# A change to a kernel

A Trainium2 kernel in raw Bass. Each change is traced through the code before it is run; then its result is given, and at the end why.

## The inputs

From the reference program:

~~~python
kernel_name = 'mk_adaln_d1_jaxref_r4_884b7f'
~~~

The reference program's inputs, by name, type and shape:

~~~text
L0_attn_x: float32 [2, 1024, 512]
L0_attn_Wq: float32 [512, 2048]
L0_attn_Wk: float32 [512, 512]
L0_attn_Wv: float32 [512, 512]
L0_attn_Wo: float32 [2048, 512]
L0_ffn_w_gate_up: float32 [4096, 512]
L0_ffn_w_proj: float32 [512, 2048]
L0_c: float32 [2, 512]
L0_wmod: float32 [512, 3072]
~~~

## The kernel

This version passes the check below. Parts that the changes do not touch are left out, as marked.

~~~python
from contextlib import ExitStack
import concourse.bass as bass
import numpy as np
from concourse import mybir
ALU = mybir.AluOpType
ACT = mybir.ActivationFunctionType
AX = mybir.AxisListType
F32 = mybir.dt.float32
F32R = mybir.dt.float32r
BF16 = mybir.dt.bfloat16
P = 128
B, S, E = 2, 1024, 512
# ... lines 13 to 17 left out
CT = E // P
# ... lines 19 to 53 left out
class Vectors:
    def __init__(self, nc, ctx, p_32):
# ... lines 56 to 59 left out
        self.late = [flat[:, at:at + size].rearrange("p (k v e) -> p k v e", k=CT, v=2) for at in (0, 2 * GQ * 9 * P - size)]
# ... lines 61 to 68 left out
    def load_gates(self, sp, wmod):
        for v in range(2):
            sp.dma_start(self.late[1][:, :, v, :], mod_columns(wmod)[:, :, GATE[v], :]).then_inc(self.gate_in, 16)
# ... lines 72 to 80 left out
def split_weights(act, w_raw, w_hi, k_scaled, whi_ready, scaled, before=None):
# ... lines 82 to 87 left out
class LateRows:
    def __init__(self, nc, ctx):
# ... lines 90 to 94 left out
        self.link, self.var_ready, self.sqrt_done, self.xn_ready, self.tr_done, self.h_ready, self.split_done = [sem(n) for n in (
# ... lines 96 to 135 left out
def prologue(nc, ps, x, c, wmod, ident_in, ident, modT, hT_hi, hT_lo, vectors, late, load_first, load_tables, w_in, w_raw,
             w_hi, w_lo, k_scaled, whi_ready, w_ready):
    with ExitStack() as ctx:
# ... lines 139 to 152 left out
        tr_done, h_ready, split_done = late.tr_done, late.h_ready, late.split_done
        block = ctx.enter_context(nc.Block())
        @block.sync
        def _(sp):
# ... lines 157 to 159 left out
            def load_x(n, to):
                sp.dma_start(to, x[n * 512:(n + 1) * 512, :].rearrange("(t p) e -> p t e", p=P)).then_inc(late.x_in[n], 16)
# ... lines 162 to 167 left out
            load_x(2, late.xt[:, 0])
            for v, place in enumerate((SHIFT[1], SCALE[1])):
                sp.dma_start(vectors.late[0][:, :, v, :], wm_v[:, :, place, :]).then_inc(vectors.late_in, 16)
            load_x(3, late.xt[:, 1])
        @block.scalar
        def _(act):
# ... lines 174 to 178 left out
                act.activation(modT[:, v].rearrange("p k b -> p (k b)"), ps[:, MOD_BANK + v, 0:CT * B], ACT.Identity,
                               bias=float(v)).then_inc(modT_done, 1)
            def modulate(k):
                act.wait_ge(tr_done, k + 1)
                shift, scale = mod_of(modT, 0, k)
                act.activation(h32[:, k, :], ps[:, turned_bank(0, k), :], ACT.Identity, bias=shift, scale=scale)
                act.activation(hT_hi[:, k, cols_of(0)], ps[:, turned_bank(0, k), :], ACT.Identity, bias=shift, scale=scale).then_inc(h_ready, 1)
            act.wait_ge(c_in, 16)
            act.activation(cs_rows, c_rows, ACT.Silu).then_inc(silu_done, 1)
            late.root(act, 0)
            mod_row(0)
            mod_row(1)
            mod_vector(0)
            mod_vector(1)
            act.wait_ge(modT_done, 2)
            modulate(0)
            late.root(act, 1)
            for k in range(1, CT):
                modulate(k)
            act.wait_ge(w_in, 48)
            split_weights(act, w_raw, w_hi, k_scaled, whi_ready, 1)
        @block.vector
        def _(dve):
            def low(k):
                dve.wait_ge(h_ready, k + 1)
                dve.tensor_tensor(hT_lo[:, k, cols_of(0)], h32[:, k, :], hT_hi[:, k, cols_of(0)].bitcast(F32),
                                  ALU.subtract).then_inc(split_done, 1)
            dve.wait_ge(c_turned, 1)
            dve.tensor_copy(cs[:], ps[:, C_BANK, 0:B * CT]).then_inc(cs_ready, 1)
            for n in range(2):
                late.statistics(dve, n, xt[n])
                late.normalise(dve, n, xt[n], xn[n])
            for k in range(CT):
                low(k)
            dve.wait_ge(whi_ready, 1)
            dve.tensor_tensor(w_lo[:], w_raw[:], w_hi[:].bitcast(F32), ALU.subtract).then_inc(w_ready, 1)
        @block.tensor
        def _(pe):
            def transposes(n, k):
                if CT * n + k >= H_RING:
                    pe.wait_ge(h_ready, CT * n + k - H_RING + 1)
                late.turn(pe, n, k, ps[:, turned_bank(n, k), :], xn[n], ident)
            pe.wait_ge(id_in, 16)
            pe.wait_ge(silu_done, 1)
            pe.transpose(ps[:, C_BANK, 0:B * CT], cs_rows, ident[0:B * CT, 0:B * CT]).then_inc(c_turned, 1)
            pe.wait_ge(cs_ready, 1)
            for v in range(2):
                pe.wait_ge(wm_in[v], 16)
                vectors.product(pe, ps[0:B, MOD_BANK + v, :], wm, v).then_inc(mod_done, 1)
            transposes(0, 0)
            for v in range(2):
                pe.wait_ge(row_ready, v + 1)
                vectors.turn(pe, ps[:, MOD_BANK + v, :], m_rows[:, v, :], ident).then_inc(mod_turned, 1)
            for k in range(1, CT):
                transposes(0, k)
            for k in range(CT):
                transposes(1, k)
STEPS = 72
BIG = [7, 6, 5, 4]
TILES = [(p, i, j) for p in range(4) for i in (BIG[p], 7 - BIG[p]) for j in range(i + 1)]
NT = len(TILES)
PAIRS = 8
LAG = 2
P_RING = 3
S_BANK, T_BANK, O_BANK, X_BANK = 0, 4, 6, 7
ROWS = [(0, 0), (0, 1), (0, 2), (0, 3), (1, 0), (1, 1), (1, 2), (1, 3)]
ROW_AT = [0, 1, 3, 4, 5, 6, 6, 7]
ROW_BANK = [0, 2, 0, 2, 0, 1, 2, 3]
ROW_FREED = [3, 2, 2, 2, 2, 3, 3, 4]
RB = PAIRS * len(ROWS)
ROWS_BEFORE = 8
X_USES = [("kv", 1, 1, 1), ("v", 1, 0, 7), ("qx", 1, 0, 9), ("qx", 1, 1, 14), ("qy", 1, 0, 19), ("qy", 1, 1, 24),
          ("kv", 0, 0, 31), ("kv", 0, 1, 36), ("v", 0, 0, 42), ("qx", 0, 0, 44), ("qx", 0, 1, 49), ("qy", 0, 0, 54),
          ("qy", 0, 1, 59), ("kv", 1, 0, 68)]
X_HERE = 6
LAST_ROW = {("qx", 0): 39, ("qy", 0): 55, ("qx", 1): 7, ("qy", 1): 23}
X_BODY = len(X_USES)
DEN_COLS = 32
UNITS, UNIT_STEPS = 6, 12
UW = 512
# ... lines 259 to 266 stand in the diff
CONSTS_AT, KEYS_AT, QUERY_SWAP = 52, 12, 59
class Events:
    def __init__(self, sem, amounts, here):
        self.sem, self.per = sem, sum(amounts)
        self.upto = [sum(amounts[:n + 1]) for n in range(len(amounts))]
        self.early = self.per - sum(amounts[:here]) if here is not None else 0
    def await_(self, eng, g, n):
        n, more = n % len(self.upto), n // len(self.upto)
        value = g * self.per + (self.upto[n] + self.early + more * self.per)
        if not (isinstance(value, int) and value <= 0):
            eng.wait_ge(self.sem, value)
WN = GQ * D + 2 * D
def load_weights(sp, wq, wk, wv, w_raw, w_in, g):
    for w, at, n in ((wq, 0, GQ * D), (wk, GQ * D, D), (wv, GQ * D + D, D)):
        src = w.rearrange("(k p) (g n) -> g p k n", p=P, g=KVH)
        sp.dma_start(w_raw[:, :, at:at + n], src[bass.ds(g, 1)].rearrange("g p k n -> (g p) k n")).then_inc(w_in, 16)
def attention(nc, ps, wq, wk, wv, w_gu, w_p, consts_in, w_in, w_raw, cos, sin, mask, ident, hT_hi, hT_lo, ot_dram, rden_dram,
              tern_gu, tern_p, o_sb, o_out, load_first_weights,
              w_hi, w_lo, p_32, k_scaled, whi_ready, w_ready, vectors, late, modT, gates_dram, wmod, spare):
    with ExitStack() as ctx:
        sb = lambda n, s, d: ctx.enter_context(nc.sbuf_tensor(n, s, d))
        sem = lambda n: ctx.enter_context(nc.semaphore("b_" + n))
        q_hl = sb("q_hl", [P, GQ, S], F32R)
        p_hi = sb("p_hi", [P, P_RING, 512], F32R)
        p_lo = sb("p_lo", [P, P_RING, 512], F32R)
        v_hl, k_hh = [None, sb("v_hl1", [P, ST, P], F32R)], [None, sb("k_hh1", [P, S], F32R)]
        v_hl[0], k_hh[0] = sb("v_hl0", [P, ST, P], F32R), sb("k_hh0", [P, S], F32R)
        ident_b = sb("ident_b16", [P, P], BF16)
        mask_b = sb("mask_b16", [P, P], BF16)
        rot_c = sb("rot_c", [P, 2, 512], F32)
        rot_s = sb("rot_s", [P, 2, 512], F32)
        rot_x = sb("rot_x", [P, 2, 512], F32)
        k_l0 = sb("k_l0", [P, B, S], F32R)
        o_low = sb("o_low", [D, 2, 512], F32)
        rd_all = sb("rd_all", [D, 2, 512], F32)
        negm = sb("negm", [P, len(ROWS)], F32)
        den = sb("den", [P, 2, len(ROWS)], F32)
        rd = sb("rd_b", [P, 2, DEN_COLS], F32)
        rd_turned = sb("rd_turned", [P, 2, DEN_COLS], F32)
        wf = sb("wf", [P, UW], F32)
        w_abs = sb("w_abs", [P, UW], BF16)
        w_sign = sb("w_sign", [P, UW], BF16)
        w_hat = sb("w_hat", [P, UW], BF16)
        gsum = sb("gsum", [P, NG], F32)
        gscale = sb("gscale", [P, NG], BF16)
        above = sb("above", [P, NG], F32)
        consts_ready, pads_ready = [sem(n) for n in ("consts_ready", "pads_ready")]
        s_ready, max_ready, p_ready, t_ready, phi_ready, plo_ready, pv_done = [sem(n) for n in (
            "s_ready", "max_ready", "p_ready", "t_ready", "phi_ready", "plo_ready", "pv_done")]
        o_copied, o_added, o_scaled = sem("o_copied"), sem("o_added"), sem("o_scaled")
        o_shifted = [sem("o_shifted%d" % i) for i in range(2)]
        x_ready, x_used, vt_ready, khi_ready, k_ready, vhi_ready = [sem(n) for n in (
            "x_ready", "x_used", "vt_ready", "khi_ready", "k_ready", "vhi_ready")]
        swapped, rotated, qhi_ready, qlo_ready, q_placed = [[sem("%s%d" % (n, i)) for i in range(2)] for n in (
            "swapped", "rotated", "qhi_ready", "qlo_ready", "q_placed")]
        rd_ready, rd_flipped, rd_out = [sem(n) for n in ("rd_ready", "rd_flipped", "rd_out")]
        rd_in = [sem("rd_in%d" % i) for i in range(2)]
        wf_in, abs_ready, sign_ready, gsum_ready, gscale_ready, above_ready, picked, hat_ready, dif_ready, mag_ready, tern_ready, tern_out = [
            sem("t_" + n) for n in ("in", "abs", "sign", "gsum", "gscale", "above", "picked", "hat", "dif", "mag", "tern", "out")]
        block = ctx.enter_context(nc.Block())
        rows_s = Events(s_ready, [1] * RB, RB - ROWS_BEFORE)
        rows_m = Events(max_ready, [1] * RB, RB - ROWS_BEFORE)
        rows_p = Events(p_ready, [1] * RB, RB - ROWS_BEFORE)
        tiles_t, tiles_hi, tiles_lo, tiles_pv = [Events(s, [1] * STEPS, None) for s in (t_ready, phi_ready, plo_ready, pv_done)]
        blocks_o, blocks_a, blocks_s = [Events(s, [1] * (2 * PAIRS), None) for s in (o_copied, o_added, o_scaled)]
        blocks_shift, blocks_rd, blocks_out = [[Events(s, [16] * PAIRS, None) for s in pair] for pair in (o_shifted, rd_in, o_out)]
        uses_x, uses_done = [Events(s, [1] * X_BODY, X_HERE) for s in (x_ready, x_used)]
        KV = [n for n, x in enumerate(X_USES) if x[0] == "kv"]
        KV_HERE = len([n for n in KV if n < X_HERE])
        V = [n for n, x in enumerate(X_USES) if x[0] == "v"]
        V_HERE = len([n for n in V if n < X_HERE])
        kv_vt, kv_lo = [Events(s, [1] * len(KV), KV_HERE) for s in (vt_ready, k_ready)]
        kv_hi = Events(khi_ready, [2] * len(KV), KV_HERE)
        v_high = Events(vhi_ready, [1] * len(V), V_HERE)
        BUF = [[n for n, x in enumerate(X_USES) if x[0] != "v" and x[2] == buf] for buf in range(2)]
        BUF_HERE = [len([n for n in uses if n < X_HERE]) for uses in BUF]
        QBUF = [[n for n in uses if X_USES[n][0] != "kv"] for uses in BUF]
        QBUF_HERE = [len([n for n in uses if n < X_HERE]) for uses in QBUF]
        buf_swap = [Events(swapped[i], [32 if X_USES[n][0] == "kv" else 64 for n in BUF[i]], BUF_HERE[i]) for i in range(2)]
        buf_sum = [Events(rotated[i], [1] * len(BUF[i]), BUF_HERE[i]) for i in range(2)]
# ... lines 347 to 443 left out
        def late_h32(n, k):
            return spare[:, k // 2, k % 2, :] if n == 1 else late.h32[k // 2][:, k % 2, :]
        @block.sync
        def _(sp):
# ... lines 448 to 461 left out
            def place(g, n):
                kind, unit, hp, _ = X_USES[n]
                buf = buf_of(n)
                if g < 0 and kind == "qx":
                    sp.wait_ge(late.xn_ready, 3 + hp)
# ... lines 467 to 482 left out
            def step(body, T):
# ... lines 484 to 499 left out
                if body.before(T, GATE_LOAD):
                    sp.wait_ge(vectors.late_done, 2)
                    vectors.load_gates(sp, wmod)
                if body.before(T, GATE_STORE):
# ... lines 504 to 517 left out
        def _(pe):
# ... lines 519 to 522 left out
            def project(g, n, k):
                kind, unit, part, _ = X_USES[n]
                if k == 0:
                    if n == X_HERE:
                        splits_lo.await_(pe, g, 0)
                    if g < 0 and n == X_HERE + 1:
                        pe.wait_ge(late.split_done, 2 * CT)
                    if g < 0 and n == X_BODY - 1:
                        pe.wait_ge(late.split_done, NCH * CT)
                    await_x(g, n)
                at = GQ * D if kind == "kv" else part * P
                w = slice(at, at + P)
                hT = [h[:, k, unit * S:(unit + 1) * S] for h in (hT_hi, hT_lo)]
                if kind == "kv":
                    hi, lo = [h[:, kv_cols(part)] for h in hT]
                    out = ps[:, X_BANK, :]
                else:
                    hi, lo = [quarters(h, kind) for h in hT]
                    out = ps[:, X_BANK, :].rearrange("p (q c) -> p q c", q=2)
                pe.matmul(out, w_hi[:, k, w], hi, start=(k == 0), stop=False)
                pe.matmul(out, w_lo[:, k, w], hi, start=False, stop=False)
                i = pe.matmul(out, w_hi[:, k, w], lo, start=False, stop=(k == CT - 1))
                if k == CT - 1:
                    i.then_inc(x_ready, 1)
            def turn_values(g, n):
                for t in range(ST):
                    i = pe.transpose(ps[:, X_BANK, t * D:(t + 1) * D], rot_c[D:P, t // 4, t % 4 * P:t % 4 * P + P],
                                     ident[D:P, D:P])
                i.then_inc(x_ready, 1)
            def scores(g, r):
                unit, _, i, h, _, k = row_of(r)
                first = (r // 8 + 1) % 4
                if g < 0 and r == RB - 8:
                    pe.wait_ge(late.h_ready, NCH * CT)
                    pe.wait_ge(consts_ready, 2)
                    pe.wait_ge(pads_ready, 1)
                if k == 0 and first == 0:
                    for n in ([7, 9, 10] if unit == 0 else [0, 2, 3]):
                        if X_USES[n][0] == "kv":
                            kv_lo.await_(pe, g, KV.index(n))
                            kv_hi.await_(pe, g, KV.index(n))
                        else:
                            q_place[buf_of(n)].await_(pe, g, QBUF[buf_of(n)].index(n))
                if k == 0 and first == 2:
                    for n in ([11, 12] if unit == 0 else [4, 5]):
                        buf = buf_of(n)
                        q_place[buf].await_(pe, g, QBUF[buf].index(n) - (len(QBUF[buf]) if unit == 0 else 0))
                rows_p.await_(pe, g, r - ROW_FREED[k])
                nk = (i + 1) * P
                q = q_hl[:, h, i * P:(i + 1) * P]
                for k0 in range(0, nk, 512):
                    n = min(512, nk - k0)
                    bank = S_BANK + ROW_BANK[k] + k0 // 512
                    pe.matmul(ps[:, bank, 0:n], q, k_hh[unit][:, k0:k0 + n], start=True, stop=False)
                    ins = pe.matmul(ps[:, bank, 0:n], q, k_l0[:, unit, k0:k0 + n], start=False, stop=(k0 + n < nk))
                pe.matmul(ps[:, bank, n - P:n], mask_b[:], ident_b[:], start=False, stop=True).then_inc(s_ready, 1)
            def turn(g, T):
                unit, parity, i, j, column, block_ = tile_of(T)
                if g == 0 and T == 0:
                    pe.wait_ge(vectors.gate_copied, 1)
                if j == 0:
                    rows_p.await_(pe, g, 8 * (T // 9) - 8 + (3 if i >= 4 else 7))
                tiles_lo.await_(pe, g, T - 2)
                for h in range(GQ):
                    ins = pe.transpose(ps[:, T_BANK + T % 2, h * P:(h + 1) * P],
                                       p_32[:, parity, h, column * P:(column + 1) * P], ident[:])
                ins.then_inc(t_ready, 1)
            def values(g, T):
                unit, parity, i, j, column, block_ = tile_of(T)
                if g == 0 and T == 0:
                    pe.wait_ge(vectors.modT_late, 2)
                if T % NT == 0:
                    n = V[1] if unit == 0 else V[0]
                    uses_done.await_(pe, g, n - (X_BODY if unit == 0 else 0))
                if j == 0:
                    blocks_o.await_(pe, g, block_ - 1)
                tiles_lo.await_(pe, g, T)
                pe.matmul(ps[:, O_BANK, :], v_hl[unit][:, j, :], p_hi[:, T % P_RING, :], start=(j == 0), stop=False)
                pe.matmul(ps[:, O_BANK, :], v_hl[unit][:, j, :], p_lo[:, T % P_RING, :], start=False,
                          stop=(j == i)).then_inc(pv_done, 1)
            def late_turns(n):
                for k in range(CT):
                    if k == 0 or n == 3:
                        pe.wait_ge(late.h_ready, 2 * CT + (k + 1 if n == 3 else 0))
                    late.turn(pe, n, k, ps[:, turned_bank(n, k), :], late.xn, ident)
# ... lines 608 to 613 stand in the diff
                vectors.product(pe, ps[0:B, T_BANK + v % 2, :], vectors.late[v // 2], v % 2).then_inc(vectors.late_done, 1)
            def step(body, T):
                for n in (2, 3):
                    if body.before(T, ROWS_TURN[n - 2]):
                        late_turns(n)
                for v in range(4):
                    if body.before(T, LATE_AT[v]):
                        late_product(v)
                if body.before(T, LATE_TURN):
                    for v in range(2):
                        pe.wait_ge(vectors.late_rows, v + 1)
                        vectors.turn(pe, ps[:, O_BANK, v * CT * B:(v + 1) * CT * B], rd_all[0:B, v, :], ident).then_inc(vectors.late_turned, 1)
                for g, n, _ in body.uses(T, 0, kinds=("v",)):
                    await_x(g, n)
                for g, t in body.tile(T, 0):
                    turn(g, t)
                for g, t in body.tile(T, LAG):
                    values(g, t)
                for g, n, k in body.uses(T, 1, CT - 1, kinds=("kv", "qx", "qy")):
                    project(g, n, k + 1)
                for g, n, _ in body.uses(T, 0, kinds=("v",)):
                    turn_values(g, n)
                for g, r in body.rows(T, 0):
                    scores(g, r)
                for g, n, k in body.uses(T, 0, kinds=("kv", "qx", "qy")):
                    project(g, n, 0)
            bodies(pe, step)
        @block.scalar
        def _(act):
            gu_g = w_gu.rearrange("(g u p) d -> g u p d", g=KVH, p=P)
            wp_g = w_p.rearrange("(u r p) (g h) -> g u p r h", u=2, p=P, g=KVH)
            tern_gu_g = tern_gu.rearrange("(g u p) d -> g u p d", g=KVH, p=P)
            tern_p_g = tern_p.rearrange("(u r p) (g h) -> g u p r h", u=2, p=P, g=KVH)
            def shift(g, n):
                blocks_o.await_(act, g, n)
                act.dma_start(o_low[:, n % 2, :], o_sb[D:P, n % 2, :]).then_inc(o_shifted[n % 2], 16)
            def store_unit(g, u):
                to = unit_of(g, u, tern_gu_g, tern_p_g)
                units_tern.await_(act, g, u)
                act.dma_start(to, unit_tile(u, w_hat)).then_inc(tern_out, 16)
            def high(g, T):
                tiles_t.await_(act, g, T)
                tiles_pv.await_(act, g, T - P_RING)
                act.copy(p_hi[:, T % P_RING, :], ps[:, T_BANK + T % 2, :]).then_inc(phi_ready, 1)
            def copy_out(g, n):
                pair, small = divmod(n, 2)
                if g == 0 and n == 0:
                    act.wait_ge(vectors.gates_out, 16 * 2 * NCH)
                tiles_pv.await_(act, g, 9 * pair + (8 if small else BIG[pair % 4]))
                blocks_out[n % 2].await_(act, g, n // 2 - 1)
                act.copy(o_sb[:, n % 2, :], ps[:, O_BANK, :]).then_inc(o_copied, 1)
            def exponentials(g, r):
                unit, parity, i, h, column, k = row_of(r)
                rows_m.await_(act, g, r)
                nk = (i + 1) * P
                s = ps[:, S_BANK:S_BANK + 4, :].rearrange("p b c -> p (b c)")[:, ROW_BANK[k] * 512:ROW_BANK[k] * 512 + nk]
                act.activation(p_32[:, parity, h, column * P:column * P + nk], s, ACT.Exp, bias=negm[:, k:k + 1], scale=1.0,
                               accum_out=den[:, parity, k:k + 1]).then_inc(p_ready, 1)
            def late_modulate(n, k):
                act.wait_ge(late.tr_done, CT * n + k + 1)
                if n == 3:
                    act.wait_ge(late.split_done, 2 * CT + k + 1)
                shift, scale = mod_of(modT, n, k)
                turned = ps[:, turned_bank(n, k), :]
                act.activation(late_h32(n, k), turned, ACT.Identity, bias=shift, scale=scale)
                act.activation(hT_hi[:, k, cols_of(n)], turned, ACT.Identity, bias=shift, scale=scale).then_inc(late.h_ready, 1)
            def step(body, T):
                for n in range(1, NCH):
                    for k in range(CT):
                        if body.before(T, ROWS_MOD[n - 1][k]):
                            late_modulate(n, k)
                    if n > 1 and body.before(T, ROWS_ROOT[n - 2]):
                        late.root(act, n)
                if body.before(T, CONSTS_AT):
                    act.wait_ge(consts_in, 48)
                    act.copy(ident_b[:], ident[:]).then_inc(consts_ready, 1)
                    act.copy(mask_b[:], mask[:]).then_inc(consts_ready, 1)
                for v in range(2):
                    if body.before(T, LATE_ROWS[v]):
                        act.wait_ge(vectors.late_done, v + 1)
                        act.copy(rd_all[0:B, v, :], ps[0:B, T_BANK + v, :]).then_inc(vectors.late_rows, 1)
                if body.before(T, LATE_TURN + 1):
# ... lines 696 to 743 left out
        def _(dve):
# ... lines 745 to 786 left out
            def late_low(n, k):
                dve.wait_ge(late.h_ready, CT * n + k + 1)
                dve.tensor_tensor(hT_lo[:, k, cols_of(n)], late_h32(n, k), hT_hi[:, k, cols_of(n)].bitcast(F32),
                                  ALU.subtract).then_inc(late.split_done, 1)
            def step(body, T):
                for n in range(1, NCH):
                    if n > 1 and body.before(T, ROWS_STAT[n - 2]):
                        late.statistics(dve, n, late.xt[:, n - 2])
                    if n > 1 and body.before(T, ROWS_NORM[n - 2]):
                        if n == 3:
                            dve.wait_ge(late.tr_done, 3 * CT)
                        late.normalise(dve, n, late.xt[:, n - 2], late.xn)
# ... lines 799 to 801 left out
                for n in range(5):
                    if body.before(T, GATE_STEPS + n):
# ... lines 804 to 1119 left out
def feed_forward(nc, x2_dram, gates_dram, out, ident, modT, gu_bf, wp_bf, gu_f, wp_f, rows, x2_out):
    with ExitStack() as ctx:
# ... lines 1122 to 1147 left out
        (gu_saved, wp_saved, gu_ready, wp_ready, gb_in, link_rms, tr_done, h32_ready,
         h_split, h_ready, gate_ready, up_ready, sg_ready, a_ready, ahi_ready, alo_ready, used, sq_ready, ssq_ready,
# ... lines 1150 to 1181 left out
        def _(pe):
# ... lines 1183 to 1212 left out
            def gate_up(n, parity, m):
# ... lines 1214 to 1222 left out
                for half, ready in ((0, gate_ready), (1, up_ready)):
                    for k in range(CT):
                        if m == 0 and half == 0:
                            pe.wait_ge(h_ready, CT * n + (k + 1))
# ... lines 1227 to 1249 left out
        def modulate(act, n, pair):
            act.wait_ge(mod_picked, n + 1)
            for k in (2 * pair, 2 * pair + 1):
                act.wait_ge(tr_done, n * CT + k + 1)
                if n or pair:
                    act.wait_ge(h_ready, n * CT + k - 1)
# ... lines 1256 to 1312 left out
        def _(dve):
# ... lines 1314 to 1321 left out
            def split(n, parity, k):
# ... lines 1323 to 1325 left out
                dve.tensor_tensor(h_lo[:, parity, k, :], h32[:, k % 2, :], h_hi[:, parity, k, :].bitcast(F32), ALU.subtract).then_inc(h_ready, 1)
# ... lines 1327 to 1393 left out
def transformer_block(nc, x, wq, wk, wv, wo, w_gu, w_p, c, wmod, cos_in, sin_in, mask_in, ident_in, out):
# ... lines 1395 to 1405 left out
    with ExitStack() as outer:
# ... lines 1407 to 1415 left out
        with ExitStack() as ctx:
# ... lines 1417 to 1428 left out
            late = LateRows(nc, ctx)
# ... lines 1430 to 1434 left out
            ps = ctx.enter_context(nc.psum_tensor("ps_b", [P, 8, 512], F32))
            with ExitStack() as early:
                late.place(nc, early)
                prologue(nc, ps, rows, c, wmod, ident_in, ident, modT, hT_hi, hT_lo, vectors, late, load_first, load_tables, w_in,
                         w_raw, w_hi, w_lo, k_scaled, whi_ready, w_ready)
            attention(nc, ps, wq, wk, wv, w_gu, w_p, consts_in, w_in, w_raw, cos, sin, mask, ident, hT_hi, hT_lo, ot_dram,
                      rden_dram, tern_gu, tern_p, o_sb, o_out, load_first_weights,
                      w_hi, w_lo, p_32, k_scaled, whi_ready, w_ready, vectors, late, modT, gates_dram, wmod, wo_raw)
# ... lines 1443 to 1464 left out
    arrays.update(in_cos=cos, in_sin=sin, in_mask=np.where(k > q, np.float32(NEG), np.float32(0)).astype(np.float32),
                  in_identity=np.eye(P, dtype=np.float32))
# ... lines 1467 to 1472 left out
~~~

## The check

Each version is built for the chip and then run in the instruction-level simulator with its race detector on. The run must end, and the outputs must be finite and agree with the reference within bounds. A version can fail by a data race, a semaphore race, a deadlock, NaN or inf, wrong values, a read of memory that it has not written, or a refusal by the build. The simulator fills memory that was never written with NaN and refuses most reads of bytes that still belong to an earlier tile. The race detector takes semaphore waits and drains, with what follows from them, as order. Queue order serves between TensorE's matmuls and transposes, except in the row-tile case below; on another engine it does not order a compute instruction's write after an earlier compute instruction's read, whatever the distance. It also counts as data races, when nothing orders them, two engines on one PSUM bank and 32-partition quadrant, reads included; two matmuls from different row tiles of one tiling mode into one bank and quadrant; and two Pool instructions in which different Q7 cores both read or both write the same 16 partitions, the cores being counted from each operand's start partition. A wait on an engine's compute instruction covers its earlier compute instructions. Most reads of SBUF or PSUM bytes last written under another tensor's name are refused, padding included.

## Change 1, to the kernel above

~~~diff
--- before.py
+++ after.py
@@ -259,8 +259,8 @@
 NG = UW // QG
 START = 28
 W_HIGH, W_LOW, W_LOAD, WO_LOAD = 28, 29, 2, 4
-LATE_AT, LATE_TURN, LATE_ROWS = (53, 53, 64, 66), 70, (58, 58)
-GATE_LOAD, GATE_STEPS, GATE_STORE = 56, 67, 71
+LATE_AT, LATE_TURN, LATE_ROWS = (35, 41, 64, 66), 70, (45, 45)
+GATE_LOAD, GATE_STEPS, GATE_STORE = 50, 67, 71
 ROWS_STAT, ROWS_ROOT, ROWS_NORM, ROWS_TURN = (36, 49), (41, 50), (44, 54), (48, 58)
 ROWS_MOD = ((28, 29, 30, 31), (49, 50, 51, 51), (59, 60, 61, 62))
 ROWS_LOW = ((31, 32, 33, 34), (55, 55, 56, 56), (59, 60, 61, 62))
@@ -608,6 +608,7 @@
             def late_product(v):
                 if v == 0:
                     pe.wait_ge(vectors.late_in, 32)
+                    pe.wait_ge(late.h_ready, 2 * CT)
                 if v >= 2:
                     pe.wait_ge(vectors.gate_in, 32)
                     pe.wait_ge(vectors.late_rows, v - 1)
~~~

### Trace

1. The diff, hunk by hunk.
   - `LATE_AT` (53,53,64,66) becomes (35,41,64,66). PE products 0 and 1 write `ps[0:B, T_BANK + v % 2]`, banks 4 and 5, earlier.
   - `LATE_ROWS` (58,58) becomes (45,45). ACT copies banks 4 and 5 into `rd_all` earlier.
   - `GATE_LOAD` 56 becomes 50. SP writes `vectors.late[1]` earlier.
   - `late_product(0)` gains `pe.wait_ge(late.h_ready, 2 * CT)`, that is 8.

2. Does product 0 at step 35 overwrite a bank that chunk 1's modulation still reads? The prologue turns chunk 1 with `transposes(1, k)`, and ACT drains it at `ROWS_MOD[0]` = 28..31. The body of `turned_bank` is left out, so bank 4 or 5 may be among its banks. ACT increments `h_ready` four times in the prologue and four times for n=1, so 8 means the last chunk-1 read is complete. Earlier ACT reads of `MOD_BANK` are covered by the same wait. The DVE read of `C_BANK` precedes `cs_ready`, which PE already awaited. Product 1 at 41 follows on PE's queue. This is what the added wait closes.

3. Can that wait hang? ACT needs only `tr_done` 5..8 for n=1, all from prologue transposes, and none of it depends on PE step 35. `late_in` 32 comes from two 16-count DMAs issued in the prologue. Both waits can be met.

4. Late turns for chunk 2 are at 48. Do they write banks 4/5 before ACT's copy at 45? The new copy has no edge to them except through the bank choice. In the passing order, turn(2) ran at 48, ACT read at 49..51, and the products wrote banks 4/5 at 53 with only the `late_in` wait. The printed PE waits in between (use 10 at 49 through `await_x`) concern X_BANK, with no printed edge to chunk 2's modulation. A shared bank there would have been an unordered ACT read against a PE write, so the chunk-2 banks exclude 4/5. `scores` waits `h_ready` 16 before writing banks 0..3, which fits turns placed there. For chunk 3, PE turns at 58 in the printed lines wait only `h_ready` 9..12, signalled before the old ACT copy at 58. The same reasoning excludes 4/5.

5. Order of the copies: ACT waits `late_done` 1 and 2 at step 45. PE produces them at 35 and 41, in order. Between those PE steps lies use 7 (36..39), which needs `split_done` 8, from `ROWS_LOW[0]` = 31..34, and X evacuation of use 6. Nothing there needs ACT step 45 or later. No cycle is found.

6. Is `rd_all` free at 45? Attention tensors may take the space of prologue tensors placed through `late.place(nc, early)`. `late.xt[:, 1]` is read until `ROWS_NORM` 54, so an overlay with `rd_all` would race now. The placement of qx waits `late.xn_ready, 3 + hp`, which ties `xt` to `q_hl`: xt is 2·4·512·4 = 16 KiB and `q_hl` is 4·1024·4 = 16 KiB if GQ=4. `rd_all` is allocated far later, after `rot_*` and `k_l0`. `xn` and `h32` stay live through 58..62, past the old copy at 58, so they cannot share its bytes. The exact layout is left out; the printed lines speak against an overlay. The next readers of `rd_all` are the turns at `LATE_TURN` 70, behind `late_rows`.

7. Gate load at 50: SP waits `late_done` 2, from PE step 41, then writes `late[1]`. With GQ=4 and size 4·2·512 = 4096 elements, `late[0]` is 0..4095 and `late[1]` is 5120..9215 of 9216. These are disjoint, and the product reads are awaited anyway. The region is part of `p_32`, whose first exponentials come with the last eight rows, after `scores` waits for `h_ready` 16, past step 59. Is SP blocked into a cycle? PE up to step 41 needs only SP work placed before step 50. Products 2 and 3 still wait `gate_in` 32.

8. Reuse of banks 4/5 by product 2 at 64: it waits `late_rows` 1, and product 3 waits 2. Both counts come from ACT in order. `late_done` still counts 0,1,2,3 from PE alone, so no increment can satisfy the wrong wait. Operands, shapes and start partitions are unchanged, and semaphore waits are legal on PE.

9. Weighing: no printed line gives a failure. The riskiest new access is product 0 into bank 4 at step 35, against chunk 1's ACT reads. The added `pe.wait_ge(late.h_ready, 2 * CT)` closes it. The residue is the unseen layout around `rd_all` and the tail of `p_32`. A pass is forecast.

Verdict before the run: it passes the check (chance of passing: 86 in 100).

### Result

The version passed the check. It also gave the right result on a Trainium2 chip.

## Why change 1 passed

A near version failed with a data race:

~~~text
PsumBankConflict: PSUM bank conflict (core 0): PE WRITE(ps_b) and the earlier Activation READ(ps_b) both use PSUM bank 4, partitions 0-31, and nothing orders them: the earlier instruction is Activation instruction #19 and engine PE is only synchronized with Activation instructions through #17.
Prior Instruction I-10970 : ACT Activation out=[dt.float32r@hT_hi_set+512:[[8192, 128], [1, 512]]] in=[dt.float32@ps_b_set+2048:[[4096, 128], [1, 512]], dt.float32@modT_set:[[32, 128], [1, 1]], dt.float32@modT_set+8:[[32, 128], [1, 1]], 0] func=ActivationFunctionType.Identity  update:S[a_h]++1
[cut]
~~~

From that version to this one:

~~~diff
--- before.py
+++ after.py
@@ -609,4 +609,5 @@
                 if v == 0:
                     pe.wait_ge(vectors.late_in, 32)
+                    pe.wait_ge(late.h_ready, 2 * CT)
                 if v >= 2:
                     pe.wait_ge(vectors.gate_in, 32)
~~~

The place most easily broken is PE's first late product, now at step 35 (`LATE_AT` starts with 35). `late_product(0)` writes `ps[0:B, T_BANK + v % 2, :]`, which is bank 4. ACT's chunk-1 modulation, at `ROWS_MOD[0]` = 28 to 31, reads `turned_bank(1, k)`. The message puts one of those reads in bank 4: `ps_b_set+2048` with 512 elements to a bank, and an output at `hT_hi_set+512`, the start of chunk 1 for k = 0.

Without the new wait, PE was synchronized with ACT only through #17, and the read is #19. PE's `split_done` wait of `2 * CT`, which carries `h_ready` 8 through DVE's `late_low`, belongs to use 7 at step 36, one step too late. In the kernel before the change the products stood at 53, behind that wait.

`pe.wait_ge(late.h_ready, 2 * CT)` waits for 8: four increments from the prologue and four from chunk 1, so every chunk-1 read is finished. Product 1 follows it on PE. The wait closes no cycle, because chunk 1's transposes are issued in the prologue.

The rule that two engines on one bank and quadrant need an order comes from the message and the stated check; the Trainium skill's PSUM page gives the same rule for the chip.

The trace in hindsight. The forecast was right. Step 2 decided it: it named the bank 4 or 5 reads of chunk 1 and the added wait. It left the bank as "may be"; the message settles it as bank 4 for k = 0. Step 5 placed use 7's `split_done` 8 at 36, between products 0 and 1, but did not say that this was the first wait which had ordered product 0 after chunk 1's reads before the change.

Step 8 is false where it says "`late_done` still counts 0,1,2,3": four increments take it to 1, 2, 3, 4.

Steps 4, 6 and 7 rested partly on left-out lines: the remaining `turned_bank` values and `await_x`, the layout around `rd_all`, and the size and naming of `vectors.late`. The passing run settles those doubts for the simulator, and the correct chip result agrees.

To carry over. When a PSUM write is moved earlier in a step schedule, find the wait that ordered it after the bank's last reader on the other engine and check that this wait still comes before the new place, or that a new wait with the full count does.
